# Early load scheduling: first expert unit's samples issued from two DMA queues, and the order of the last shared-weight and first expert-weight cuts

A Trainium2 kernel in raw Bass, reviewed for correctness before it was run.

## The reference

~~~python
import numpy as np
import jax
import jax.numpy as jnp
def _softmax(x, axis=-1):
    return jax.nn.softmax(x, axis=axis)
def _gelu(x):
    return jax.nn.gelu(x, approximate=True)
def _silu(x):
    return jax.nn.silu(x)
def _sigmoid(x):
    return jax.nn.sigmoid(x)
def _layernorm(x, axis=-1, eps=1e-05):
    m = jnp.mean(x, axis=axis, keepdims=True)
    v = jnp.var(x, axis=axis, keepdims=True)
    return (x - m) / jnp.sqrt(v + eps)
def _scatter_add(tgt, idx, src, axis=0):
    return tgt.at[idx].add(src)
def _segment_sum(src, seg, n):
    return jax.ops.segment_sum(src, seg, n)
kernel_name = 'mk_cond_resid_d2_seqx_r4_6b2098'
def setup_inputs(seed: int=0):
    np.random.seed(seed)
    _w = jnp.asarray
    def _rec_inputs():
        import jax
        import jax.numpy as jnp
        _rk = jax.random.key(seed)
        x = -0.0003929 + 0.9999 * jax.random.normal(jax.random.fold_in(_rk, 1), (128, 64, 256), jnp.float32)
        _lenS = 64 - jax.random.randint(jax.random.fold_in(_rk, 7), (128,), 0, max(1, 64 // 4) + 1, jnp.int32)
        _lenS2 = 64 - jax.random.randint(jax.random.fold_in(_rk, 8), (128,), 0, max(1, 64 // 4) + 1, jnp.int32)
        itok_B_0_2 = jax.random.randint(jax.random.fold_in(_rk, 11), (128,), 0, 3, jnp.int32)
        condB_zX = jax.random.uniform(jax.random.fold_in(_rk, 12), (128,), jnp.float32, 0.0, 0.983423)
        condB_zY = jax.random.uniform(jax.random.fold_in(_rk, 13), (128,), jnp.float32, 0.0, 0.979075)
        condB_zR = jax.random.uniform(jax.random.fold_in(_rk, 14), (128,), jnp.float32, 0.0, 0.9968)
        return (x, itok_B_0_2, condB_zX, condB_zY, condB_zR)
    x, itok_B_0_2, condB_zX, condB_zY, condB_zR = _rec_inputs()
    def _L0_cond_setup():
        import jax, jax.numpy as jnp
        import numpy as np
        B, S, D, F, E = (8, 512, 256, 1024, 5)
        def _dense(x, wi_, wo_):
            return jax.nn.relu(x @ wi_) @ wo_
        key = jax.random.key(seed)
        ks = jax.random.split(key, 9)
        sc = 0.02
        return {'hidden_states': jax.random.normal(ks[0], (B, S, D), jnp.float32), 'type_label': jax.random.randint(ks[1], (B,), 0, E, jnp.int32), 'wi': jax.random.normal(ks[2], (E, D, F), jnp.float32) * sc, 'wo': jax.random.normal(ks[3], (E, F, D), jnp.float32) * sc, 'swi': jax.random.normal(ks[4], (2, D, F), jnp.float32) * sc, 'swo': jax.random.normal(ks[5], (2, F, D), jnp.float32) * sc, 'g1': jax.random.normal(ks[6], (3 * D, D), jnp.float32) * sc, 'g2': jax.random.normal(ks[7], (D, 3), jnp.float32) * sc}
    _L0_cond_all = _L0_cond_setup()
    _L0_cond_in = {k: v for k, v in _L0_cond_all.items() if k in ('wi', 'wo', 'swi', 'swo', 'g1', 'g2')}
    del _L0_cond_all
    def _L1_cond_setup():
        import jax, jax.numpy as jnp
        import numpy as np
        key = jax.random.key(seed)
        k1, k2, k3, k4 = jax.random.split(key, 4)
        B, H, W = (64, 256, 256)
        return {'y': jax.random.uniform(k1, (B, H, W), dtype=jnp.float32), 'zX': jax.random.uniform(k2, (B, 1), dtype=jnp.float32), 'zY': jax.random.uniform(k3, (B, 1), dtype=jnp.float32), 'zR': jax.random.uniform(k4, (B, 1), dtype=jnp.float32), 'dx': 1, 'dy': 1}
    _L1_cond_all = _L1_cond_setup()
    _L1_cond_in = {k: v for k, v in _L1_cond_all.items() if k in ()}
    del _L1_cond_all
    return {'x': x, 'itok_B_0_2': itok_B_0_2, 'condB_zX': condB_zX, 'condB_zY': condB_zY, 'condB_zR': condB_zR, 'L0_cond_wi': _L0_cond_in['wi'], 'L0_cond_wo': _L0_cond_in['wo'], 'L0_cond_swi': _L0_cond_in['swi'], 'L0_cond_swo': _L0_cond_in['swo'], 'L0_cond_g1': _L0_cond_in['g1'], 'L0_cond_g2': _L0_cond_in['g2']}
def reference(x, itok_B_0_2, condB_zX, condB_zY, condB_zR, L0_cond_wi, L0_cond_wo, L0_cond_swi, L0_cond_swo, L0_cond_g1, L0_cond_g2):
    import jax
    import jax.numpy as jnp
    def _L0_cond_ref(hidden_states, type_label, wi, wo, swi, swo, g1, g2):
        import jax, jax.numpy as jnp
        import numpy as np
        B, S, D, F, E = (8, 512, 256, 1024, 5)
        def _dense(x, wi_, wo_):
            return jax.nn.relu(x @ wi_) @ wo_
        x = hidden_states
        s0 = _dense(x, swi[0], swo[0])
        s1 = _dense(x, swi[1], swo[1])
        wi_sel = wi[type_label]
        wo_sel = wo[type_label]
        h = jax.nn.relu(jnp.einsum('bsd,bdf->bsf', x, wi_sel))
        eo = jnp.einsum('bsf,bfd->bsd', h, wo_sel)
        gate_in = jnp.concatenate([eo[:, 0], s0[:, 0], s1[:, 0]], axis=-1)
        w = jax.nn.softmax(jax.nn.relu(gate_in @ g1) @ g2, axis=-1)
        w = w[:, :, None, None]
        return eo * w[:, 0] + s0 * w[:, 1] + s1 * w[:, 2]
    def _L1_cond_ref(y, zX, zY, zR, dx, dy):
        import jax, jax.numpy as jnp
        import numpy as np
        yp_x = jnp.pad(y, ((0, 0), (0, 0), (1, 1)), mode='reflect')
        lap_x = (yp_x[:, :, :-2] - 2.0 * y + yp_x[:, :, 2:]) / (dx * dx)
        yp_y = jnp.pad(y, ((0, 0), (1, 1), (0, 0)), mode='reflect')
        lap_y = (yp_y[:, :-2, :] - 2.0 * y + yp_y[:, 2:, :]) / (dy * dy)
        du_dt = zX[:, :, None] * lap_x + zY[:, :, None] * lap_y + zR[:, :, None] * y * (1.0 - y)
        return du_dt
    x = x + _L0_cond_ref(x, itok_B_0_2, L0_cond_wi, L0_cond_wo, L0_cond_swi, L0_cond_swo, L0_cond_g1, L0_cond_g2)
    x = x + _L1_cond_ref(x, condB_zX[:, None], condB_zY[:, None], condB_zR[:, None], 1, 1)
    return x
_drawn_inputs = setup_inputs
def setup_inputs(seed=0):
    import zlib
    import numpy as np
    out = dict(_drawn_inputs(seed))
    spreads = {}
    factors = {'L0_cond_g1': 8.0, 'L0_cond_g2': 8.0}
    for name, (base, spread) in spreads.items():
        noise = np.random.default_rng([zlib.crc32(name.encode()), seed]).standard_normal(out[name].shape)
        drawn = base * np.exp(spread * noise) if base else spread * noise
        out[name] = jnp.asarray(drawn.astype(out[name].dtype))
    for name, factor in factors.items():
        out[name] = (out[name] * factor).astype(out[name].dtype)
    return out
~~~

## The kernel before

This version passed the check below.

~~~python
from contextlib import ExitStack
import concourse.bass as bass
from concourse import mybir
F32 = mybir.dt.float32
F32R = mybir.dt.float32r
I32 = mybir.dt.int32
ALU = mybir.AluOpType
ACT = mybir.ActivationFunctionType
AX_X = mybir.AxisListType.X
NS, S, D, F, E = 128, 64, 256, 1024, 5
NC = F // 128
NBIG, NSMALL = 14, 7
NU = NBIG + NSMALL
NSLOT = 8 * NBIG + 4 * NSMALL
NT = NS // 8
RING = 4
NH = 4
LAG = 2
CUTS = {(0, 0): (0, 0), (0, 2): (0, 2), (0, 3): (0, 1), (0, 5): (0, 3), (0, 6): (1, 0), (0, 7): (1, 2),
        (1, 3): (1, 1), (1, 4): (2, 0), (1, 6): (2, 2), (1, 5): (1, 3)}
POOL_CUTS = {(0, 0), (0, 2)}
ROWS_AT = 3
class Count:
    def __init__(self, sem):
        self.sem = sem
        self.n = 0
    def up(self, k=1):
        self.n += k
        return self.n
def cond_resid_program(nc, x, itok, zx, zy, zr, wi, wo, swi, swo, g1, g2, out):
    eo_d = nc.dram_tensor("eo_scratch", (NS + NSLOT, S, D), F32, kind="Internal").ap()
    ctx = ExitStack()
    with ctx:
        def sb(name, shape, dt=F32, c=ctx):
            return c.enter_context(nc.sbuf_tensor(name, shape, dt))
        def sem(name):
            return Count(ctx.enter_context(nc.semaphore(name)))
        SWH = [sb(f"swh{i}", [128, 2, F], F32R) for i in range(2)]
        SWL = [sb(f"swl{i}", [128, 2, F], F32R) for i in range(2)]
        SWO = [sb(f"swo{i}", [128, NC, 2 * D], F32R) for i in range(2)]
        HH = sb("hh", [128, NH, 512], F32R)
        HL = sb("hl", [128, NH, 512], F32R)
        XH = [sb(f"xh{i}", [128, 2, 512], F32R) for i in range(2)]
        XL = [sb(f"xl{i}", [128, 2, 512], F32R) for i in range(2)]
        XF = sb("xf", [128, 2, 128])
        HF = sb("hf", [128, NH, 128])
        XS = [sb(f"xs{i}", [128, 4, D]) for i in range(2)]
        EO = [sb(f"eo{i}", [128, 4, D]) for i in range(2)]
        ident = sb("ident", [128, 128])
        ltri = sb("ltri", [128, 128])
        ones = sb("ones", [128, 128])
        rowi = sb("rowi", [128, NSLOT])
        b8 = sb("b8", [128, 128])
        outdef = sb("outdef", [1, NSLOT])
        pid = sb("pid", [128, 3], I32)
        pidf = sb("pidf", [128, 3])
        itk = sb("itk", [128, 1], I32)
        cols = sb("cols", [128, 3])
        tmp = sb("tmp", [128, 24])
        oneh = sb("oneh", [128, E])
        ci = sb("ci", [128, 3, E], I32)
        rows6 = sb("rows6", [128, 6, E])
        pick = sb("pick", [128, 5, E])
        picked = sb("picked", [128, 5])
        ranki = sb("ranki", [128, 2], I32)
        msel = sb("msel", [128, NSLOT])
        rowf = sb("rowf", [1, 2, NSLOT])
        tab = sb("tab", [1, 3, NSLOT], I32)
        S01 = sb("s01", [128, 2, D])
        gT = sb("gT", [128, 6, 128])
        g2s = sb("g2s", [128, 2, 3])
        sm = sb("sm", [128, 12])
        vals = sb("vals", [128, 6])
        WB = sb("wb", [128, 6, NT])
        NZ = sb("nz", [128, NT])
        C2 = sb("c2", [128, NT])
        with ExitStack() as early:
            EWH = [sb(f"ewh{i}", [128, 2, F], F32R, early) for i in range(2)]
            EWL = [sb(f"ewl{i}", [128, 2, F], F32R, early) for i in range(2)]
            EWO = [sb(f"ewo{i}", [128, NC, 2 * D], F32R, early) for i in range(2)]
            RW = [sb(f"rw{i}", [128, 1024], F32, early) for i in range(4)]
        EI = [sb(f"ei{i}", [128, 4, D]) for i in range(2)]
        Y = [sb(f"y{i}", [128, 6, D]) for i in range(2)]
        SS = sb("ss", [128, 4, D])
        QQ = sb("qq", [128, 4, D])
        OT = [sb(f"ot{i}", [128, 4, D]) for i in range(2)]
        g1s = sb("g1s", [128, 6, D])
        E0 = sb("e0", [128, D])
        z1 = sb("z1", [128, 2, 128])
        selb = sb("selb", [128, 128])
        wx = sb("wx", [128, 6, NT])
        mask16 = sb("mask16", [128, NT])
        ring = [ctx.enter_context(nc.psum_tensor(f"ring{i}", [128, 512], F32)) for i in range(RING)]
        acc = [ctx.enter_context(nc.psum_tensor(f"acc{i}", [128, 512], F32)) for i in range(4)]
        s_rp = sem("s_rp")
        s_ra = sem("s_ra")
        s_rf = sem("s_rf")
        s_h = sem("s_h")
        s_ap = sem("s_ap")
        s_aa = sem("s_aa")
        s_af = sem("s_af")
        s_ws = [[sem(f"s_ws{i}{p}") for p in range(4)] for i in range(2)]
        s_wx = [sem(f"s_wx{i}") for i in range(4)]
        s_wa = sem("s_wa")
        s_wd = sem("s_wd")
        s_wp = sem("s_wp")
        s_x = [sem(f"s_x{i}") for i in range(2)]
        s_st = [sem(f"s_st{i}") for i in range(2)]
        s_v = sem("s_v")
        s_q = sem("s_q")
        s_p = sem("s_p")
        s_it = sem("s_it")
        s_z = sem("s_z")
        s_g = sem("s_g")
        s_e0 = sem("s_e0")
        s_ei = [sem(f"s_ei{i}") for i in range(2)]
        s_hal = [sem(f"s_hal{i}") for i in range(2)]
        s_out = [sem(f"s_out{i}") for i in range(2)]
        pe, act, dve, sp, pool = [], [], [], [], []
        def wait(q, s, n):
            if n > 0:
                q.append(lambda e: e.wait_ge(s.sem, n))
        def vstep(fn, *waits):
            for s, n in waits:
                wait(dve, s, n)
            wait(dve, s_v, s_v.n)
            dve.append(lambda e: fn(e).then_inc(s_v.sem, 1))
            return s_v.up()
        def item_pe(fn, *waits):
            r = s_rp.n
            bank = ring[r % RING]
            wait(pe, s_rf, r - RING + 1)
            for s, n in waits:
                wait(pe, s, n)
            pe.append(lambda e: fn(e, bank).then_inc(s_rp.sem, 1))
            s_rp.up()
            return r
        def pool_step(fn):
            pool.append(lambda e: fn(e).then_inc(s_p.sem, 1))
            return s_p.up()
        v_pid = pool_step(lambda e: e.iota(pid[:, 0:1], [[1, 1]], base=0, channel_multiplier=1))
        pool_step(lambda e: e.memset(ones[:], 1.0))
        v_row = pool_step(lambda e: e.iota(rowi[:], [[1, NSLOT]], base=0, channel_multiplier=0,
                                           allow_small_or_imprecise_dtypes=True))
        wait(pool, s_p, s_p.n)
        v_ltri = pool_step(lambda e: e.affine_select(
            out=ltri[:], in_=ones[:], compare_op=ALU.is_ge, fill=0.0, base=-1,
            pattern=[[1, 128]], channel_multiplier=-1))
        v_ident = pool_step(lambda e: e.affine_select(
            out=ident[:], in_=ones[:], compare_op=ALU.is_equal, fill=0.0, base=0,
            pattern=[[-1, 128]], channel_multiplier=1))
        pool_step(lambda e: e.iota(b8[:], [[0, 16], [1, 8]], base=0, channel_multiplier=0,
                                   allow_small_or_imprecise_dtypes=True))
        v_const = pool_step(lambda e: e.iota(outdef[:], [[1, NSLOT]], base=NS, channel_multiplier=0,
                                             allow_small_or_imprecise_dtypes=True))
        def dma(q, s, to, of, *waits):
            for w, n in waits:
                wait(q, w, n)
            q.append(lambda e: e.dma_start(to, of).then_inc(s.sem, 16))
            return s.up(16)
        col = lambda a: a.rearrange("(p a) -> p a", a=1)
        dma(act, s_it, itk[:], col(itok))
        tile_x = {}
        tile_x[0] = dma(sp, s_x[0], XS[0][:, 0, :], x[:, 0, :])
        def perm_part1():
            T = lambda i: tmp[:, i:i + 1]
            vstep(lambda e: e.memset(cols[:, 1:2], 1.0))
            vstep(lambda e: e.memset(rows6[:, 3:5, 0:1], 0.0))
            vstep(lambda e: e.tensor_scalar(pid[:, 1:2], pid[:, 0:1], 7, None, ALU.bitwise_and), (s_p, v_pid))
            vstep(lambda e: e.tensor_scalar(pid[:, 2:3], pid[:, 0:1], 3, None, ALU.logical_shift_right))
            vstep(lambda e: e.tensor_copy(pidf[:], pid[:]))
            vstep(lambda e: e.tensor_copy(cols[:, 0:1], pidf[:, 0:1]))
            vstep(lambda e: e.tensor_copy(T(0), itk[:]), (s_it, 16))
            vstep(lambda e: e.tensor_scalar(T(1), T(0), 0.0, float(E), ALU.is_lt, ALU.mult))
            vstep(lambda e: e.tensor_tensor(T(2), T(0), T(1), ALU.add))
            vstep(lambda e: e.tensor_scalar(cols[:, 2:3], T(2), 0.0, float(E - 1), ALU.max, ALU.min))
            return vstep(lambda e: e.tensor_scalar(oneh[:], rowi[:, 0:E], cols[:, 2:3], None, ALU.is_equal),
                         (s_p, v_row))
        def perm_part2(r):
            bank = ring[r % RING]
            T = lambda i: tmp[:, i:i + 1]
            wait(dve, s_rp, r + 1)
            vstep(lambda e: e.tensor_copy(rows6[:, 5, :], bank[:, 0:E]))
            wait(dve, s_v, s_v.n)
            dve.append(lambda e: e.tensor_scalar(ci[:, 0, :], bank[:, E:2 * E], 3.0, None, ALU.add)
                       .then_inc(s_rf.sem, 1))
            s_rf.up()
            steps = []
            def later(fn, *waits):
                steps.append(lambda: vstep(fn, *waits))
            later(lambda e: e.tensor_scalar(ci[:, 1, :], ci[:, 0, :], 2, None, ALU.logical_shift_right),
                  (s_rf, s_rf.n))
            later(lambda e: e.tensor_scalar(ci[:, 2, :], ci[:, 0, :], 3, None, ALU.logical_shift_right))
            later(lambda e: e.tensor_copy(rows6[:, 0:2, :], ci[:, 1:3, :]))
            later(lambda e: e.scalar_tensor_tensor(rows6[:, 2, :], rows6[:, 1, :], -2.0, rows6[:, 0, :],
                                                   ALU.mult, ALU.add))
            for k in range(1, E):
                later(lambda e, k=k: e.tensor_tensor(rows6[:, 3:5, k:k + 1], rows6[:, 3:5, k - 1:k],
                                                     rows6[:, 1:3, k - 1:k], ALU.add))
            later(lambda e: e.tensor_tensor(T(3), rows6[:, 3, E - 1:E], rows6[:, 1, E - 1:E], ALU.add))
            later(lambda e: e.tensor_tensor(pick[:], rows6[:, 1:6, :],
                                            oneh[:].unsqueeze(1).to_broadcast([128, 5, E]), ALU.mult))
            later(lambda e: e.tensor_reduce(picked[:], pick[:], AX_X, ALU.add))
            pairs, before, odd, rank = (picked[:, a:a + 1] for a in (0, 2, 3, 4))
            later(lambda e: e.tensor_copy(ranki[:, 0:1], rank))
            later(lambda e: e.tensor_scalar(ranki[:, 1:2], ranki[:, 0:1], 2, None, ALU.logical_shift_right))
            later(lambda e: e.tensor_copy(T(4), ranki[:, 1:2]))
            later(lambda e: e.scalar_tensor_tensor(T(5), T(4), -4.0, rank, ALU.mult, ALU.add))
            later(lambda e: e.scalar_tensor_tensor(T(6), before, 2.0, T(4), ALU.mult, ALU.add))
            later(lambda e: e.scalar_tensor_tensor(T(7), T(3), 2.0, odd, ALU.mult, ALU.add))
            later(lambda e: e.tensor_tensor(T(8), T(6), T(7), ALU.subtract))
            later(lambda e: e.scalar_tensor_tensor(T(9), pairs, 2.0, T(4), ALU.mult, ALU.is_gt))
            later(lambda e: e.tensor_tensor(T(10), T(8), T(9), ALU.mult))
            later(lambda e: e.tensor_tensor(T(11), T(10), T(7), ALU.add))
            later(lambda e: e.scalar_tensor_tensor(T(12), T(11), 4.0, T(5), ALU.mult, ALU.add))
            later(lambda e: e.tensor_scalar(msel[:], rowi[:], T(12), None, ALU.is_equal))
            return steps
        def piece_src(a, b, p):
            if p < 2:
                return a[:, :, p * 512:(p + 1) * 512]
            return b[:, (p - 2) * 4:(p - 1) * 4, :]
        def wi_view(a):
            return a.rearrange("(k p) f -> p k f", p=128)
        def wo_view(b):
            return b.rearrange("(c p) d -> p c d", p=128)
        def raw(ws, p):
            flat = EO[p // 2][:].rearrange("q j d -> q (j d)") if (ws, p) in ((1, 0), (1, 2)) else RW[p][:]
            return flat.rearrange("q (k f) -> q k f", k=2) if p < 2 else \
                flat.rearrange("q (c d) -> q c d", c=4)
        def raw_free(ws, p):
            if ws == 0 or (ws, p) in ((1, 0), (1, 2)):
                return []
            old = ws - 2 if ws == 2 and p in (0, 2) else ws - 1
            waits = [cut[old, p]]
            if old < 2:
                g = 8 * old + (3 if p in (0, 2) else 7)
                waits.append((s_rp, item_of[g] + 1) if p < 2 else h_free[g])
            return waits
        def load_piece(ws, p, src):
            q = act if (ws, p) in ((1, 1), (1, 3)) else sp
            return dma(q, s_ws[ws][p], raw(ws, p), src, *raw_free(ws, p))
        cut = {}
        def cut_piece(ws, p, wt, free):
            wh, wl, woc = wt
            if p < 2:
                hi, lo = wh[:, :, p * 512:(p + 1) * 512], wl[:, :, p * 512:(p + 1) * 512]
            else:
                hi, lo = woc[:, (p - 2) * 4:(p - 1) * 4, 0:D], woc[:, (p - 2) * 4:(p - 1) * 4, D:2 * D]
            wait(act, *((s_ws[ws][p], 16) if ws < 2 else (s_wx[p], 16 * (ws - 1))))
            wait(act, s_ap, free)
            act.append(lambda e: e.activation(hi, raw(ws, p), ACT.Copy).then_inc(s_wa.sem, 1))
            q, s = (pool, s_wp) if (ws, p) in POOL_CUTS else (dve, s_wd)
            wait(q, s_wa, s_wa.up())
            q.append(lambda e: e.tensor_tensor(lo, raw(ws, p), hi.bitcast(F32), ALU.subtract).then_inc(s.sem, 1))
            cut[ws, p] = (s, s.up())
        xt_item = {}
        xt_free = {}
        def transpose_items(tile, kind):
            slot = tile % 2
            src = XS[slot]
            hi, lo = XH[slot], XL[slot]
            def item(blocks):
                def go(e, bank):
                    for k, j, c in blocks:
                        m = e.transpose(bank[:, c:c + 128], src[:, j, k * 128:(k + 1) * 128], ident[:])
                    return m
                def run():
                    r = item_pe(go, (s_x[slot], tile_x[tile]), (s_p, v_ident))
                    bank = ring[r % RING]
                    xt_item[tile] = r
                    if kind == "pre":
                        wait(dve, s_rp, r + 1)
                        dve.append(lambda e: e.tensor_copy(XF[:].rearrange("p k n -> p (k n)"), bank[:, 0:256])
                                   .then_inc(s_rf.sem, 1))
                        s_rf.up()
                        return
                    if kind == "big":
                        k = blocks[0][0]
                        h_, l_, ps = hi[:, k, :], lo[:, k, :], bank[:]
                    else:
                        h_, l_ = hi[:, :, 0:256], lo[:, :, 0:256]
                        ps = bank[:].rearrange("p (k n) -> p k n", k=2)
                    wait(act, s_rp, max(r + 1, xt_free.get(tile - 2, 0)))
                    act.append(lambda e: e.activation(h_, ps, ACT.Copy).then_inc(s_ra.sem, 1))
                    wait(dve, s_ra, s_ra.up())
                    dve.append(lambda e: e.tensor_tensor(l_, ps, h_.bitcast(F32), ALU.subtract)
                               .then_inc(s_rf.sem, 1))
                    s_rf.up()
                    assert s_rf.n == r + 1
                return run
            if kind == "big":
                return [item([(k, j, j * 128) for j in range(4)]) for k in range(2)]
            if kind == "small":
                return [item([(k, j, k * 256 + j * 128) for k in range(2) for j in range(2)])]
            return [item([(k, 0, k * 128) for k in range(2)])]
        passes = []
        passes.append(dict(kind="pre", tile=0, nb=1, n=128, w=(SWH[0], SWL[0], SWO[0]), ws=0, i=0))
        passes.append(dict(kind="pre", tile=0, nb=1, n=128, w=(SWH[1], SWL[1], SWO[1]), ws=1, i=1))
        for u in range(NU):
            big = u < NBIG
            passes.append(dict(kind="exp", tile=1 + u, nb=4 if big else 2, n=512 if big else 256,
                               w=(EWH[u % 2], EWL[u % 2], EWO[u % 2]), ws=2 + u, i=u))
        for t in range(NT):
            for b in range(2):
                passes.append(dict(kind="sh", tile=1 + NU + t, nb=4, n=512,
                                   w=(SWH[b], SWL[b], SWO[b]), ws=b, i=t, b=b))
        kind_of = {0: "pre"}
        for q in passes[2:]:
            kind_of[q["tile"]] = "small" if q["n"] == 256 else "big"
        chunks = [(n, c) for n in range(len(passes)) for c in range(NC)]
        item_of = {}
        bank_free = [0] * 4
        acc_up = {}
        h_free = {}
        st_val = {}
        y_free = {}
        def first_product(g):
            n, c = chunks[g]
            q = passes[n]
            wh, wl, _ = q["w"]
            xh, xl = XH[q["tile"] % 2], XL[q["tile"] % 2]
            w = q["n"]
            def go(e, bank):
                cs = slice(c * 128, (c + 1) * 128)
                for k in range(2):
                    e.matmul(bank[:, 0:w], wh[:, k, cs], xh[:, k, 0:w], start=(k == 0), stop=False)
                    e.matmul(bank[:, 0:w], wh[:, k, cs], xl[:, k, 0:w], start=False, stop=False)
                    m = e.matmul(bank[:, 0:w], wl[:, k, cs], xh[:, k, 0:w], start=False, stop=(k == 1))
                return m
            def plain(e, bank):
                rw = raw(n, c // 4)
                for k in range(2):
                    m = e.matmul(bank[:, 0:128], rw[:, k, c % 4 * 128:(c % 4 + 1) * 128], XF[:, k, :],
                                 start=(k == 0), stop=(k == 1))
                return m
            if q["kind"] == "pre":
                item_of[g] = item_pe(plain, (s_ws[n][c // 4], ws_up[n, c // 4]), (s_rf, xt_item[0] + 1))
                return
            r = item_pe(go, cut[q["ws"], c // 4], (s_rf, xt_item[q["tile"]] + 1))
            item_of[g] = r
            if c == NC - 1:
                xt_free[q["tile"]] = r + 1
        def take_h(g):
            n, c = chunks[g]
            q = passes[n]
            w = q["n"]
            r = item_of[g]
            bank = ring[r % RING]
            if q["kind"] == "pre":
                wait(dve, s_rp, r + 1)
                wait(dve, *h_free.get(g - NH, (s_h, 0)))
                dve.append(lambda e: e.tensor_scalar(HF[:, g % NH, :], bank[:, 0:128], 0.0, None, ALU.max)
                           .then_inc(s_rf.sem, 1))
                s_rf.up()
                return
            hh, hl = HH[:, g % NH, 0:w], HL[:, g % NH, 0:w]
            wait(act, s_rp, r + 1)
            wait(act, *h_free.get(g - NH, (s_h, 0)))
            act.append(lambda e: e.activation(hh, bank[:, 0:w], ACT.Relu).then_inc(s_ra.sem, 1))
            wait(dve, s_ra, s_ra.up())
            dve.append(lambda e: e.scalar_tensor_tensor(hl, bank[:, 0:w], 0.0, hh.bitcast(F32), ALU.max,
                                                        ALU.subtract).then_inc(s_rf.sem, 1))
            s_rf.up()
            assert s_rf.n == r + 1
        def second_product(g):
            n, c = chunks[g]
            q = passes[n]
            woc = q["w"][2]
            wait(pe, s_rf, item_of[g] + 1)
            pre = q["kind"] == "pre"
            wait(pe, *((s_ws[n][2 + c // 4], ws_up[n, 2 + c // 4]) if pre else cut[q["ws"], 2 + c // 4]))
            for j in range(q["nb"]):
                js = slice(j * 128, (j + 1) * 128)
                if c == 0:
                    wait(pe, s_af, bank_free[j])
                last = (c == NC - 1)
                def go(e, j=j, js=js, last=last):
                    if pre:
                        m = e.matmul(acc[0][:, 0:D], HF[:, g % NH, :], raw(n, 2 + c // 4)[:, c % 4, :],
                                     start=(c == 0), stop=last)
                        m.then_inc(s_ap.sem if last else s_h.sem, 1)
                        return
                    e.matmul(acc[j][:, 0:2 * D], HH[:, g % NH, js], woc[:, c, :], start=(c == 0), stop=False)
                    m = e.matmul(acc[j][:, D:2 * D], HL[:, g % NH, js], woc[:, c, 0:D], start=False, stop=last)
                    if last:
                        m.then_inc(s_ap.sem, 1)
                    elif j == q["nb"] - 1:
                        m.then_inc(s_h.sem, 1)
                pe.append(go)
                if last:
                    acc_up[n, j] = s_ap.up()
            h_free[g] = (s_ap, s_ap.n) if last else (s_h, s_h.up())
        def evacuate(n):
            q = passes[n]
            if q["kind"] == "pre":
                wait(dve, s_ap, acc_up[n, 0])
                dve.append(lambda e: e.tensor_copy(S01[:, q["i"], :], acc[0][:, 0:D]).then_inc(s_af.sem, 1))
                bank_free[0] = q["done"] = s_af.up()
                return
            for j in range(q["nb"]):
                if q["kind"] == "exp":
                    dst, scale = EO[q["i"] % 2][:, j, :], None
                    if j == 0 and q["i"] < 2:
                        wait(act, *cut[1, 2 * q["i"]])
                    if j == 0 and q["i"] >= 2:
                        wait(act, s_st[q["i"] % 2], st_val[q["i"] - 2])
                else:
                    dst, scale = EO[q["b"]][:, j, :], WB[:, 1 + q["b"], q["i"]:q["i"] + 1]
                    if j == 0:
                        if q["i"] == 0:
                            wait(act, s_st[q["b"]], s_st[q["b"]].n)
                            wait(act, s_rf, wb_item + 1)
                        else:
                            wait(act, s_v, u_free[q["i"] - 1, q["b"]])
                wait(act, s_ap, acc_up[n, j])
                if scale is None:
                    act.append(lambda e, j=j, dst=dst: e.activation(dst, acc[j][:, 0:D], ACT.Copy)
                               .then_inc(s_aa.sem, 1))
                else:
                    act.append(lambda e, j=j, dst=dst, scale=scale: e.activation(
                        dst, acc[j][:, 0:D], ACT.Copy, scale=scale).then_inc(s_aa.sem, 1))
                wait(dve, s_aa, s_aa.up())
                if scale is None:
                    dve.append(lambda e, j=j, dst=dst: e.tensor_tensor(dst, acc[j][:, D:2 * D], dst, ALU.add)
                               .then_inc(s_af.sem, 1))
                else:
                    dve.append(lambda e, j=j, dst=dst, scale=scale: e.scalar_tensor_tensor(
                        dst, acc[j][:, D:2 * D], scale, dst, ALU.mult, ALU.add).then_inc(s_af.sem, 1))
                bank_free[j] = s_af.up()
            q["done"] = s_af.n
        u_free = {}
        wb_item = None
        y_done = {}
        regs = {}
        def table_value(e, q, k, row, slot, hi):
            e.reg_load(regs[q][k], tab[0:1, row, slot:slot + 1])
            return e.snap(regs[q][k], min_val=0, max_val=hi)
        def slots_of(u):
            return (8 * u, 8) if u < NBIG else (8 * NBIG + 4 * (u - NBIG), 4)
        def load_unit_weights(u, which=(0, 2, 1, 3)):
            s0, _ = slots_of(u)
            def go(e):
                v = table_value(e, "pool", 0, 2, s0, E - 1)
                a = wi[bass.ds(v, 1), :, :].rearrange("a (k p) f -> p (a k) f", p=128)
                b = wo[bass.ds(v, 1), :, :].rearrange("a (c p) d -> p (a c) d", p=128)
                for p, waits in need:
                    for w, n in waits:
                        e.wait_ge(w.sem, n)
                    e.dma_start(raw(2 + u, p), piece_src(a, b, p)).then_inc(s_wx[p].sem, 16)
            need = [(p, raw_free(2 + u, p)) for p in which]
            for p in which:
                s_wx[p].up(16)
            pool.append(go)
        def load_unit_x(u):
            tile = 1 + u
            s0, k = slots_of(u)
            slot = tile % 2
            if tile >= 2:
                wait(sp, s_rp, xt_item[tile - 2] + 1)
            def go(e):
                for b in range(k):
                    v = table_value(e, "sp", b % 4, 0, s0 + b, NS - 1)
                    e.dma_start(XS[slot][b:128:k, 0:k // 2, :],
                                x[bass.ds(v, 1), :, :].rearrange("a (p j) d -> (a p) j d", p=128 // k)) \
                        .then_inc(s_x[slot].sem, 16)
            sp.append(go)
            tile_x[tile] = s_x[slot].up(16 * k)
        def store_unit(u):
            s0, k = slots_of(u)
            wait(sp, s_af, passes[2 + u]["done"])
            def go(e):
                for b in range(k):
                    v = table_value(e, "sp", b % 4, 1, s0 + b, NS + NSLOT - 1)
                    e.dma_start(eo_d[bass.ds(v, 1), :, :].rearrange("a (p j) d -> (a p) j d", p=128 // k),
                                EO[u % 2][b:128:k, 0:k // 2, :]).then_inc(s_st[u % 2].sem, 16)
            sp.append(go)
            st_val[u] = s_st[u % 2].up(16 * k)
        def load_tile_x(t):
            tile = 1 + NU + t
            waits = [(s_rp, xt_item[tile - 2] + 1)]
            if t >= 2:
                waits.append((s_v, y_free[t - 2]))
            tile_x[tile] = dma(sp, s_x[tile % 2], XS[tile % 2][:].rearrange("p j d -> p (j d)"),
                               x[8 * t:8 * t + 8, :, :].rearrange("b (p j) d -> p b (j d)", j=4), *waits)
        ei_val = {}
        def load_tile_eo(t):
            waits = [(s_v, y_free[t - 2])] if t >= 2 else []
            ei_val[t] = dma(sp, s_ei[t % 2], EI[t % 2][:].rearrange("p j d -> p (j d)"),
                            eo_d[8 * t:8 * t + 8, :, :].rearrange("b (p j) d -> p b (j d)", j=4), *waits)
        def gate_transposes(dst0, srcs, *waits):
            def go(e, bank):
                for a, src in enumerate(srcs):
                    m = e.transpose(bank[:, a * 128:(a + 1) * 128], src, ident[:])
                return m
            r = item_pe(go, *waits)
            bank = ring[r % RING]
            n = len(srcs)
            wait(dve, s_rp, r + 1)
            dve.append(lambda e: e.tensor_copy(gT[:, dst0:dst0 + n, :].rearrange("p a n -> p (a n)"),
                                               bank[:, 0:n * 128]).then_inc(s_rf.sem, 1))
            s_rf.up()
        def gate_hidden():
            def go(e, bank):
                for m in range(2):
                    for k in range(6):
                        i = e.matmul(bank[:, m * 128:(m + 1) * 128], g1s[:, k, m * 128:(m + 1) * 128],
                                     gT[:, k, :], start=(k == 0), stop=(k == 5))
                return i
            r = item_pe(go, (s_rf, s_rf.n), (s_g, 32))
            bank = ring[r % RING]
            wait(dve, s_rp, r + 1)
            dve.append(lambda e: e.tensor_scalar(z1[:].rearrange("p a n -> p (a n)"), bank[:, 0:256], 0.0,
                                                 None, ALU.max).then_inc(s_rf.sem, 1))
            s_rf.up()
        def gate_softmax():
            def go(e, bank):
                for m in range(2):
                    i = e.matmul(bank[:, 0:3], z1[:, m, :], g2s[:, m, :], start=(m == 0), stop=(m == 1))
                return i
            r = item_pe(go, (s_rf, s_rf.n))
            bank = ring[r % RING]
            wait(dve, s_rp, r + 1)
            wait(dve, s_v, s_v.n)
            dve.append(lambda e: e.tensor_copy(sm[:, 0:3], bank[:, 0:3]).then_inc(s_rf.sem, 1))
            s_rf.up()
            vstep(lambda e: e.tensor_reduce(sm[:, 3:4], sm[:, 0:3], AX_X, ALU.max), (s_rf, s_rf.n))
            v = vstep(lambda e: e.tensor_scalar(sm[:, 4:5], sm[:, 3:4], -1.0, None, ALU.mult))
            wait(act, s_v, v)
            act.append(lambda e: e.activation(sm[:, 5:8], sm[:, 0:3], ACT.Exp, bias=sm[:, 4:5])
                       .then_inc(s_q.sem, 1))
            vstep(lambda e: e.tensor_reduce(sm[:, 8:9], sm[:, 5:8], AX_X, ALU.add), (s_q, s_q.up()))
            vstep(lambda e: e.reciprocal(sm[:, 9:10], sm[:, 8:9]))
            vstep(lambda e: e.tensor_scalar(vals[:, 0:3], sm[:, 5:8], sm[:, 9:10], None, ALU.mult))
            for a in range(3):
                v = vstep(lambda e, a=a: e.tensor_scalar(wx[:, a, :], mask16[:], vals[:, a:a + 1], None, ALU.mult))
            return v
        def gate_masks():
            vstep(lambda e: e.tensor_scalar(mask16[:], rowi[:, 0:NT], pidf[:, 2:3], None, ALU.is_equal))
            vstep(lambda e: e.tensor_scalar(selb[:], b8[:], pidf[:, 1:2], None, ALU.is_equal))
            for a in range(3, 6):
                vstep(lambda e, a=a: e.tensor_scalar(wx[:, a, :], mask16[:], vals[:, a:a + 1], None, ALU.mult),
                      (s_z, 48))
        def gate_spread(v):
            r = item_pe(lambda e, bank: e.matmul(bank[:, 0:6 * NT], selb[:],
                                                 wx[:].rearrange("p a t -> p (a t)"), start=True, stop=True),
                        (s_v, v))
            bank = ring[r % RING]
            wait(dve, s_rp, r + 1)
            dve.append(lambda e: e.tensor_copy(WB[:].rearrange("p a t -> p (a t)"), bank[:, 0:6 * NT])
                       .then_inc(s_rf.sem, 1))
            s_rf.up()
            vstep(lambda e: e.tensor_scalar(NZ[:], WB[:, 5, :], -1.0, None, ALU.mult), (s_rf, s_rf.n))
            vstep(lambda e: e.tensor_tensor(C2[:], WB[:, 3, :], WB[:, 4, :], ALU.add))
            vstep(lambda e: e.tensor_scalar(C2[:], C2[:], -2.0, 1.0, ALU.mult, ALU.add))
            vstep(lambda e: e.tensor_tensor(C2[:], C2[:], WB[:, 5, :], ALU.add))
            return r
        def inner(t):
            return Y[t % 2][:, 1:5, :]
        def residual(t):
            tile = 1 + NU + t
            sc = WB[:, 0, t:t + 1]
            y_free[t] = vstep(lambda e: e.scalar_tensor_tensor(
                inner(t), EI[t % 2][:], sc, XS[tile % 2][:], ALU.mult, ALU.add),
                (s_ei[t % 2], ei_val[t]), (s_x[tile % 2], tile_x[tile]))
        def add_u(t, b):
            v = vstep(lambda e: e.tensor_tensor(inner(t), inner(t), EO[b][:], ALU.add), (s_af, s_af.n))
            u_free[t, b] = v
            y_done[t] = v
        hal = {}
        def halos(t):
            y = Y[t % 2]
            dma(sp, s_hal[t % 2], y[8:128, 0, :], y[0:120, 4, :], (s_v, y_done[t]))
            dma(sp, s_hal[t % 2], y[0:120, 5, :], y[8:128, 1, :])
            dma(sp, s_hal[t % 2], y[0:8, 0, :], y[0:8, 2, :])
            hal[t] = dma(sp, s_hal[t % 2], y[120:128, 5, :], y[120:128, 3, :])
        def lap_x(t):
            y = inner(t)
            vstep(lambda e: e.tensor_tensor(SS[:, :, 1:D - 1], y[:, :, 0:D - 2], y[:, :, 2:D], ALU.add))
            vstep(lambda e: e.tensor_scalar(SS[:, :, 0:D:D - 1], y[:, :, 1:D:D - 3], 2.0, None, ALU.mult))
            wait(act, s_v, y_done[t])
            if t >= 1:
                wait(act, s_v, q_free[t - 1])
            act.append(lambda e: e.activation(QQ[:], y, ACT.Identity, scale=NZ[:, t:t + 1],
                                              bias=C2[:, t:t + 1]).then_inc(s_q.sem, 1))
            q_val[t] = s_q.up()
        q_val, q_free, out_val, o_done = {}, {}, {}, {}
        def react(t):
            vstep(lambda e: e.tensor_tensor(QQ[:], QQ[:], inner(t), ALU.mult), (s_q, q_val[t]))
        def add_x(t):
            vstep(lambda e: e.scalar_tensor_tensor(QQ[:], SS[:], WB[:, 3, t:t + 1], QQ[:], ALU.mult, ALU.add))
        def lap_y(t):
            y = Y[t % 2]
            vstep(lambda e: e.tensor_tensor(SS[:], y[:, 0:4, :], y[:, 2:6, :], ALU.add),
                  (s_hal[t % 2], hal[t]))
        def finish(t):
            ot = OT[t % 2]
            waits = [(s_out[t % 2], out_val[t - 2])] if t >= 2 else []
            v = vstep(lambda e: e.scalar_tensor_tensor(ot[:], SS[:], WB[:, 4, t:t + 1], QQ[:], ALU.mult, ALU.add),
                      *waits)
            q_free[t] = v
            o_done[t] = v
        def store_tile(t):
            out_val[t] = dma(sp, s_out[t % 2], out[8 * t:8 * t + 8, :, :].rearrange("b (p j) d -> p b (j d)", j=4),
                             OT[t % 2][:].rearrange("p j d -> p (j d)"), (s_v, o_done[t]))
        first = len(passes) - 2 * NT
        ws_up = {}
        def load_shared(i, p):
            ws_up[i, p] = load_piece(i, p, piece_src(wi_view(swi[i]), wo_view(swo[i]), p))
        for i, p in ((0, 0), (0, 2), (0, 1), (0, 3), (1, 0), (1, 2)):
            load_shared(i, p)
        v_oneh = perm_part1()
        def counts(e, bank):
            e.matmul(bank[:, 0:E], ltri[:], oneh[:], start=True, stop=True)
            return e.matmul(bank[:, E:2 * E], ones[:], oneh[:], start=True, stop=True)
        def rows(e, bank):
            e.matmul(bank[0:1, 0:NSLOT], cols[:, 0:1], msel[:], start=True, stop=True)
            e.matmul(bank[0:1, NSLOT:2 * NSLOT], cols[:, 1:2], msel[:], start=True, stop=True)
            return e.matmul(bank[0:1, 2 * NSLOT:3 * NSLOT], cols[:, 2:3], msel[:], start=True, stop=True)
        r = item_pe(counts, (s_v, v_oneh), (s_p, v_ltri))
        steps = perm_part2(r)
        def some(k):
            for _ in range(min(k, len(steps))):
                steps.pop(0)()
        for run in transpose_items(0, "pre"):
            run()
        some(4)
        gate_v = None
        G = len(chunks)
        for g in range(G + LAG):
            n, c = chunks[g] if g < G else (len(passes), g - G)
            q = passes[n] if n < len(passes) else dict(kind="end", i=NT)
            if n == 0 and c == ROWS_AT:
                assert not steps
                r = item_pe(rows, (s_v, s_v.n))
                bank = ring[r % RING]
                vstep(lambda e, bank=bank: e.tensor_copy(rowf[:].rearrange("p a n -> p (a n)"),
                                                         bank[0:1, 0:2 * NSLOT]), (s_rp, r + 1))
                dve.append(lambda e, bank=bank: e.tensor_copy(tab[:, 2, :], bank[0:1, 2 * NSLOT:3 * NSLOT])
                           .then_inc(s_rf.sem, 1))
                s_rf.up()
                vstep(lambda e: e.tensor_copy(tab[:, 0, :], rowf[:, 0, :]))
                for eng in (sp, pool):
                    wait(eng, s_rf, s_rf.n)
                    wait(eng, s_v, s_v.n)
                vstep(lambda e: e.scalar_tensor_tensor(rowf[:, 1, :], rowf[:, 1, :], 0.5, outdef[:],
                                                       ALU.is_lt, ALU.mult), (s_p, v_const))
                tab_v = vstep(lambda e: e.tensor_tensor(tab[:, 1, :], rowf[:, 0, :], rowf[:, 1, :], ALU.add))
                load_unit_x(0)
                load_unit_x(1)
                for a, z in enumerate((zx, zy, zr)):
                    dma(sp, s_z, vals[:, 3 + a:4 + a], col(z))
                dma(sp, s_g, g2s[:], g2.rearrange("(k p) d -> p k d", p=128))
                wait(sp, s_v, tab_v)
            last_tile = 1 + NU + NT - 1
            if q["kind"] != "end" and not (q["kind"] == "pre" and q["i"] == 0) and \
                    not (q["kind"] == "sh" and q["b"] == 0) and q["tile"] < last_tile:
                if c == 4:
                    todo = transpose_items(q["tile"] + 1, kind_of[q["tile"] + 1])
                    todo.pop(0)()
                elif c == 5 and todo:
                    todo.pop(0)()
            if n == 2 and c == 4:
                gate_transposes(2, [S01[:, a, k * 128:(k + 1) * 128] for a in range(2) for k in range(2)],
                                (s_af, passes[1]["done"]))
            if n == first:
                if c == 3:
                    gate_masks()
                if c == 6:
                    gate_transposes(0, [E0[:, k * 128:(k + 1) * 128] for k in range(2)], (s_e0, 16))
                if c == 7:
                    gate_hidden()
            if n == first + 1 and c == 0:
                gate_v = gate_softmax()
            if n == first + 1 and c == 1:
                wb_item = gate_spread(gate_v)
            if g < G:
                first_product(g)
                take_h(g)
                if n == 0:
                    some(7)
            if g >= LAG:
                second_product(g - LAG)
                if chunks[g - LAG][1] == NC - 1:
                    evacuate(chunks[g - LAG][0])
            if (n, c) in CUTS:
                ws, p = CUTS[n, c]
                cut_piece(ws, p, passes[ws]["w"], 0)
            if n == 0 and c == NC - 1:
                load_shared(1, 1)
                load_unit_weights(0, (0, 2))
            if n == 1 and c == 1:
                load_shared(1, 3)
            if 1 <= n < 1 + NU:
                u = n - 1
                when = {2: 0, 3: 2, 5: 1, 6: 3} if u else {}
                if c in when:
                    free = acc_up[u, passes[u]["nb"] - 1] if u >= 2 else 0
                    cut_piece(2 + u, when[c], passes[n + 1]["w"], free)
            if 2 <= n < 2 + NU:
                u = n - 2
                if c == 0:
                    if u + 2 < NU:
                        load_unit_x(u + 2)
                    elif u + 2 == NU:
                        load_tile_x(0)
                if c == 2 and u >= 1:
                    store_unit(u - 1)
                if c == 7 and u + 2 < NU:
                    load_unit_weights(u + 2)
            if n == first and c == 2:
                store_unit(NU - 1)
                for a in range(2):
                    wait(sp, s_st[a], s_st[a].n)
                dma(sp, s_e0, E0[:], eo_d[0:NS, 0, :])
                dma(sp, s_g, g1s[:], g1.rearrange("(k p) d -> p k d", p=128))
                load_tile_eo(0)
            if n == 2 and c == 1:
                load_unit_weights(0, (1, 3))
                cut_piece(2, 1, passes[2]["w"], 0)
            if n == 2 and c == 2:
                cut_piece(2, 3, passes[2]["w"], 0)
                load_unit_weights(1)
            if q["kind"] in ("sh", "end"):
                t = q["i"]
                if q["kind"] == "sh" and q["b"] == 1:
                    if c == 2:
                        residual(t)
                    if c == 3:
                        add_u(t, 0)
                elif t >= 1 and q["kind"] == "sh":
                    if c == 1:
                        add_u(t - 1, 1)
                        halos(t - 1)
                    if c == 2:
                        lap_x(t - 1)
                    if c == 3:
                        react(t - 1)
                    if c == 4:
                        add_x(t - 1)
                    if c == 5:
                        lap_y(t - 1)
                    if c == 6:
                        finish(t - 1)
                        store_tile(t - 1)
                if q["kind"] == "sh" and q["b"] == 0 and c == 3 and t + 1 < NT:
                    load_tile_x(t + 1)
                    load_tile_eo(t + 1)
        t = NT - 1
        add_u(t, 1)
        halos(t)
        lap_x(t)
        react(t)
        add_x(t)
        lap_y(t)
        finish(t)
        store_tile(t)
        for a in range(2):
            wait(sp, s_out[a], s_out[a].n)
        block = ctx.enter_context(nc.Block())
        @block.sync
        def _(e):
            regs["sp"] = [e.alloc_register(f"sample{k}") for k in range(4)]
            for f in sp:
                f(e)
        @block.tensor
        def _(e):
            for f in pe:
                f(e)
        @block.scalar
        def _(e):
            for f in act:
                f(e)
        @block.vector
        def _(e):
            for f in dve:
                f(e)
        @block.gpsimd
        def _(e):
            regs["pool"] = [e.alloc_register("expert")]
            for f in pool:
                f(e)
_INS = ["x", "itok_B_0_2", "condB_zX", "condB_zY", "condB_zR", "L0_cond_wi", "L0_cond_wo", "L0_cond_swi",
        "L0_cond_swo", "L0_cond_g1", "L0_cond_g2"]
def kernel(**inputs):
    import numpy as np
    import concourse.bacc as bacc
    from concourse.bass_utils import run_bass_kernel_spmd
    nc = bacc.Bacc("TRN2", target_bir_lowering=False, num_devices=1)
    arrays, args = {}, []
    for name in _INS:
        a = np.ascontiguousarray(inputs[name])
        arrays[f"in_{name}"] = a
        args.append(nc.dram_tensor(f"in_{name}", a.shape, mybir.dt.from_np(a.dtype), kind="ExternalInput").ap())
    args.append(nc.dram_tensor("out_0", (NS, S, D), F32, kind="ExternalOutput").ap())
    cond_resid_program(nc, *args)
    r = run_bass_kernel_spmd(nc, [arrays], core_ids=[0])
    return r.results[0]["out_0"]
~~~

## The change

The change shortens the start of the kernel. The eight sample loads of the first expert unit are split between the SP and ACT queues, four each, so that the table reads and DMA issues of the two halves run side by side. The cuts of the last two shared-weight pieces move to chunks 2 and 3 of the second plain pass. The first expert's own two early cuts follow at chunks 5 and 6.

~~~diff
--- before.py
+++ after.py
@@ -16,9 +16,9 @@
 RING = 4
 NH = 4
 LAG = 2
 CUTS = {(0, 0): (0, 0), (0, 2): (0, 2), (0, 3): (0, 1), (0, 5): (0, 3), (0, 6): (1, 0), (0, 7): (1, 2),
-        (1, 3): (1, 1), (1, 4): (2, 0), (1, 6): (2, 2), (1, 5): (1, 3)}
+        (1, 2): (1, 1), (1, 3): (1, 3), (1, 5): (2, 0), (1, 6): (2, 2)}
 POOL_CUTS = {(0, 0), (0, 2)}
 ROWS_AT = 3
 class Count:
     def __init__(self, sem):
@@ -456,15 +456,21 @@
             s0, k = slots_of(u)
             slot = tile % 2
             if tile >= 2:
                 wait(sp, s_rp, xt_item[tile - 2] + 1)
-            def go(e):
-                for b in range(k):
-                    v = table_value(e, "sp", b % 4, 0, s0 + b, NS - 1)
-                    e.dma_start(XS[slot][b:128:k, 0:k // 2, :],
-                                x[bass.ds(v, 1), :, :].rearrange("a (p j) d -> (a p) j d", p=128 // k)) \
-                        .then_inc(s_x[slot].sem, 16)
-            sp.append(go)
+            def go(name, these):
+                def run(e):
+                    for b in these:
+                        v = table_value(e, name, b % 4, 0, s0 + b, NS - 1)
+                        e.dma_start(XS[slot][b:128:k, 0:k // 2, :],
+                                    x[bass.ds(v, 1), :, :].rearrange("a (p j) d -> (a p) j d", p=128 // k)) \
+                            .then_inc(s_x[slot].sem, 16)
+                return run
+            if u == 0:
+                sp.append(go("sp", range(4)))
+                act.append(go("act", range(4, 8)))
+            else:
+                sp.append(go("sp", range(k)))
             tile_x[tile] = s_x[slot].up(16 * k)
         def store_unit(u):
             s0, k = slots_of(u)
             wait(sp, s_af, passes[2 + u]["done"])
@@ -638,9 +644,9 @@
                 dve.append(lambda e, bank=bank: e.tensor_copy(tab[:, 2, :], bank[0:1, 2 * NSLOT:3 * NSLOT])
                            .then_inc(s_rf.sem, 1))
                 s_rf.up()
                 vstep(lambda e: e.tensor_copy(tab[:, 0, :], rowf[:, 0, :]))
-                for eng in (sp, pool):
+                for eng in (sp, act, pool):
                     wait(eng, s_rf, s_rf.n)
                     wait(eng, s_v, s_v.n)
                 vstep(lambda e: e.scalar_tensor_tensor(rowf[:, 1, :], rowf[:, 1, :], 0.5, outdef[:],
                                                        ALU.is_lt, ALU.mult), (s_p, v_const))
@@ -767,8 +773,9 @@
             for f in pe:
                 f(e)
         @block.scalar
         def _(e):
+            regs["act"] = [e.alloc_register(f"early{k}") for k in range(4)]
             for f in act:
                 f(e)
         @block.vector
         def _(e):
~~~

## The check

The check is the build for the chip, then a run in the instruction-level simulator with its race detector on. The run must end, and the outputs must be finite and agree with the reference within bounds. The ways it can end:

A. it passes
B. a data race: two accesses to the same memory (SBUF, PSUM or DRAM) that nothing orders, a PSUM bank conflict among them
C. a semaphore race: a wait that different increments can meet, or an increment or clear that is not ordered with a wait and can change what the wait sees
D. deadlock or hang: instructions wait on each other for ever, whether the build finds the cycle, the simulator stops, or the run times out
E. NaN or inf turns up in an output or on the way
F. wrong values: finite, but they differ from the reference by more than the check allows
G. a read of memory that was never written or still holds another tile's data, or an access out of bounds
H. the build refuses the kernel: no space, an operand or instruction that the hardware rules do not allow, or a check of the builder such as low-precision accumulation
I. the chip stops the program with an error

## The review, before the run

**Sample loads on two queues (`XS[1]`, `s_x[1]`).**
- Unit 0 is tile 1, slot 1, with `slots_of(0) = (0, 8)`. SP issues b = 0..3 and ACT issues b = 4..7.
- Each DMA writes `XS[slot][b:128:k, 0:k // 2, :]`, 16 partitions at stride 8. The eight sets are disjoint and together cover 128 partitions and all four j.
- Nothing used `XS[1]` earlier, so no reuse wait is needed.
- `s_x[1]` rises by 4·16 + 4·16 = 128, and `tile_x[1]` is `16 * k` = 128. The transposes wait for the full sum, so no subset of increments can satisfy them.
- The next increments of `s_x[1]` come from unit 2. SP issues those after `wait(sp, s_rp, xt_item[tile - 2] + 1)`, meaning after PE passed the 128 wait and read the slot. Later values therefore stay unambiguous.

This is the first semaphore in the kernel incremented by DMAs of two issuing engines. It deserves the least trust, but the arithmetic closes.

**Table reads on ACT.**
- ACT reads `tab[0:1, 0, 4..7]`. Row 0 is written by the `vstep` just before `for eng in (sp, act, pool)`, and ACT now waits `s_v.n` there.
- The later DVE write goes to row 1, which is other bytes.
- `regs["act"]` is allocated before the ACT list runs. `b % 4` gives four registers, each used once.
- Unit 0 needs only rows behind this wait. SP's extra `tab_v` wait is for row 1 and the stores.
- Dynamic sources on ACT use the hardware descriptor path, as on SP. The Trainium skill's DMA page names SP and ACT as the two engines with that path.

**Deadlock from ACT's new wait.**
- ACT's entries before it are the `itk` load and cuts (0,0) and (0,2). These need only SP loads that have no waits.
- The table needs the counts and rows items, the permutation steps and `take_h` 0..2. The two earlier cuts subtract on Pool (`POOL_CUTS`), so DVE waits for no ACT compute before the table.
- No cycle exists.

**Moved cuts.**
- Piece (1,1) is loaded on the ACT queue at (0,7), behind `cut[0,1]` and item 7. Its cut is now appended at (1,2), after the load.
- Piece (1,3) is loaded at (1,1), behind `cut[0,3]` and `h_free[7]`. `second_product(7)` runs in that same step at g = 9, before the load is appended, so the key exists. Its cut follows at (1,3).
- At g = 10 DVE blocks on the cut of (1,1). ACT before that point waits for `second_product(7)`, which needs `take_h(7)`, earlier in DVE's list. No cycle exists.
- Cuts (2,0) and (2,2) at (1,5) and (1,6) wait for `s_wx[0]` and `s_wx[2]` to reach 16. Pool issued those loads behind `cut[0,0]`, item 3, `cut[0,2]` and `h_free[3]`, all earlier.
- Consumers find their keys: `cut[2,0]` (g = 13) is needed at g = 16, and `cut[2,2]` (g = 14) at g = 18. Pieces (2,1) and (2,3) keep their own places at (2,1) and (2,2).

**Raw buffers in flight.**
- `RW[1]` and `RW[3]` are overwritten for expert unit 0 at (2,1). That waits `cut[1,1]` with item 15, and `cut[1,3]` with `h_free[15]`. This covers ACT, DVE and PE readers.
- `EO` as raw storage is still guarded by `wait(act, *cut[1, 2 * q["i"]])`.
- `SWH[1]` and `SWL[1]` are not read before the shared passes. `EWH[0]` and `EWL[0]` are at first use, so `free = 0` is right.

**Counter order.** `s_wa` and `s_wd` values are taken in program order, and each is raised by one engine in that order. Reordering the dictionary moves value and increment together.

**Checked and safe.**
- PSUM: the change adds no items or banks. Where cuts moved in the ACT and DVE queues, ring banks stay gated by `s_rp` and `s_rf`.
- Numerics: the arithmetic and the sample-to-partition layout are the same.
- Closures: `go(name, these)` binds per call, and `s0`, `k` and `slot` are locals of that call.

Chances: A 88, B 3, C 4, D 2, E 0.3, F 0.7, G 0.5, H 1.3, I 0.2.

Forecast: A

## The result

The version passed the check.

## Which parts matter

Each of these was run through the same check:

- the change without its part at lines 20 to 20 (from `(1, 3): (1, 1), (1, 4): (2, 0), (1, 6): (2, 2), (1, 5): (1, 3)}`) of the kernel before: passed the check
- the change without its part at lines 460 to 466 (from `def go(e):`) of the kernel before: passed the check
- the change without its part at lines 642 to 642 (from `for eng in (sp, pool):`) of the kernel before: read memory that it had not written, or went out of bounds ("RuntimeError: Attempt to read data for sbuf tensor tab (id: 43) accessed memory that's uninitialized")

## Why

**The table wait on ACT.** This place decides the case. The new half of the loads runs on ACT: `act.append(go("act", range(4, 8)))`. Its `table_value` calls do `e.reg_load(regs[q][k], tab[0:1, row, slot:slot + 1])` on row 0, slots 4 to 7.

Row 0 is written by DVE in `vstep(lambda e: e.tensor_copy(tab[:, 0, :], rowf[:, 0, :]))`. The next lines include `for eng in (sp, act, pool):` and `wait(eng, s_v, s_v.n)`, so the value waited for counts that very copy.

With that one-word part left out, the check ended with "Attempt to read data for sbuf tensor tab (id: 43) accessed memory that's uninitialized". Without it, ACT has only the `itk` load and the cuts (0,0) and (0,2) ahead of its table reads, and none of these waits for DVE's table.

The part adds two waits and the run removed both. By the code, row 0 is covered by `s_v`, while the `s_rf` wait covers row 2, which Pool reads. Dropping only one of them was not run.

**The new wait closes no cycle.** In ACT's list it stands behind the two cuts, and it waits for DVE. DVE's work up to the table takes nothing from ACT's compute, because those two cuts subtract on Pool: `POOL_CUTS = {(0, 0), (0, 2)}`. A DVE cut among them would also have come earlier in both lists.

**One semaphore, two issuing engines.** SP and ACT each send four DMAs that raise `s_x[1]` by 16, which makes 128. `tile_x[tile] = s_x[slot].up(16 * k)` gives 16 · 8 = 128, so the transposes of tile 1 start only when all eight have landed.

Had the count covered only one half, 64, increments from any of the eight DMAs could have met the wait (not run). Unit 2's loads, the next to raise `s_x[1]`, sit behind `wait(sp, s_rp, xt_item[tile - 2] + 1)`.

The eight destinations `XS[slot][b:128:k, 0:k // 2, :]` have different remainders modulo 8, so the two queues never write the same bytes.

**The moved cuts.**
- Piece (1,1) is loaded on ACT at (0,7) and cut at (1,2).
- Piece (1,3) is loaded on ACT at (1,1) and cut at (1,3).

The loop appends from `CUTS` before `if n == 1 and c == 1:`. A cut of (1,3) placed at (1,1) would therefore put ACT's wait on `s_ws[1][3]` first and the load that raises it later in the same ACT list, so ACT would wait for ever (not run).

The load of (1,3) also waits for `h_free[7]`. `second_product(7)` is appended in the same step, g = 9, ahead of the load. It needs `take_h(7)`, which DVE holds well before its own wait for the cut at g = 10.

The reuse of `RW[1]` and `RW[3]` at (2,1) still finds `cut[1, 1]` and `cut[1, 3]`, because both cuts are appended earlier and `raw_free` looks them up by piece.

**What the runs leave open.** Without the new cut order the kernel passed, and without the split it passed. Each of these two parts thus passed the check with or without the other, with ACT's new wait kept in place, and neither repairs the other. No run shown gives a time, so the gain from either is not shown.

## On a chip

The pass does not show whether issuing from two queues is any faster. The Trainium skill's page "DMA: Bandwidth & Descriptors" says that DMAs from SP and ACT share the same 16 DMA engines and that several issuers save only sequencer issue time. That page also says that only a full count proves that data has landed, which fits the wait for 128; no chip run is shown.

## The review in hindsight

The forecast was right. The step that decided it is under "Table reads on ACT": row 0 "is written by the `vstep` just before `for eng in (sp, act, pool)`, and ACT now waits `s_v.n` there". The run without that part fails on a read of unwritten `tab`, and by the code ACT's reads are the ones left without a wait, so the review tied safety to the right line.

The place it trusted least was the shared count on `s_x[1]`. It closed that with 4·16 + 4·16 = 128 and with the gate before unit 2, and the pass agrees. It also checked the order of load and cut inside ACT's list, which is where the moved entries could have hung. No real flaw is seen.

## What to carry to other kernels

When work moves to another engine's queue, list everything it reads and check that the new engine has a wait that covers each writer, directly or through an engine that waited for it; the old engine's waits do not carry over by themselves. Here one missing name in the list of waiting engines turned a pass into a read of unwritten memory. When one semaphore is raised by DMAs from two queues that can be in flight together, wait for the sum of all of them, since by the Trainium skill's page "DMA: Bandwidth & Descriptors" a smaller value does not say which bytes have landed.
